# A change to a kernel

A Trainium2 kernel in raw Bass. Each change is traced through the code before it is run; then its result is given, and at the end why.

## The inputs

From the reference program:

~~~python
kernel_name = 'mk_vit_tower_cls_d1_tok_img256_84b0ac'
~~~

The reference program's inputs, by name, type and shape:

~~~text
x: float32 [16, 512, 512, 1]
cls_tok: float32 [1, 1, 256]
L0_tok_pos_emb: float32 [4096, 64]
L0_tok_dense_w: float32 [256, 256]
L0_tok_dense_b: float32 [256]
L0_attn_W_Q: float32 [256, 256]
L0_attn_W_K: float32 [256, 256]
L0_attn_W_V: float32 [256, 256]
L0_ffn_router_w: float32 [8, 256]
L0_ffn_w1: float32 [8, 256, 256]
L0_ffn_b1: float32 [8, 256]
L0_ffn_w2: float32 [8, 256, 256]
L0_ffn_b2: float32 [8, 256]
~~~

## The kernel

This version passes the check below. Parts that the changes do not touch are left out, as marked.

~~~python
from contextlib import ExitStack
import numpy as np
import concourse.bass as bass
from concourse import mybir
F32 = mybir.dt.float32
F32R = mybir.dt.float32r
U32 = mybir.dt.uint32
I32 = mybir.dt.int32
BF16 = mybir.dt.bfloat16
ALU = mybir.AluOpType
ACT = mybir.ActivationFunctionType
AX = mybir.AxisListType
P = 128
IMG, PATCH = 512, 16
B = 16
D = 256
KC = D // P
S = (IMG // PATCH) ** 2
TILES = 4
W = TILES * P
NJ = S // W
NB = B * NJ
E = 8
GAMMA = 0.96875
DECAY = GAMMA ** P
EPS = 1e-5
TOKENS = B * (S + 1)
DX = D + E
QKV = 2 * KC * D + KC * DX
REC = D + 16
AT_SHARE, AT_ROW = D, D + E
REGION = TOKENS + W
DUMMY = E
NX = (2 * TOKENS + E * (W - 1)) // W
STEPS = 4
NX = -(-NX // STEPS) * STEPS
MIN_X = -(-2 * TOKENS // W)
MOST = -(-TOKENS // W)
SCATTERS = 16 * 2 * TILES
ADDS = 16 * TILES
PADS = 16 * (NX - MIN_X + 2 + -(-(NX - MIN_X) // 2) + E)
def vit_kernel(nc, x_fm, pos_fm, dense_w, dense_b, bias_cols, cls_rows, wq, wk, wv, router_fm, w1, b1_fm, w2, b2,
               rope, mask, ident, iota, before, rows, cls_row, pad_row, starts, steps, numbers, adds_before, odd_rows, out):
    assert NX - MOST > 0
    records = nc.dram_tensor("records", [E * REGION + NX * W, REC], F32, kind="Internal").ap()
    top = ExitStack()
    with top:
        def sem(name):
            return top.enter_context(nc.semaphore(name))
        def wait(eng, s, value):
            if not isinstance(value, int) or value > 0:
                eng.wait_ge(s, value)
        def sb(name, shape, dt=F32):
            return top.enter_context(nc.sbuf_tensor(name, shape, dt))
        pair = [top.enter_context(nc.psum_tensor(f"pair{n}", [P, 2, 512], F32)) for n in range(4)]
        raw = sb("raw", [P, E, 2, KC, D])
        expert_of = sb("expert_of", [P, NX], I32)
        record_of = sb("record_of", [P, NX], I32)
        adds_due = sb("adds_due", [P, NX], I32)
        pad = sb("pad", [P, TILES, REC])
        ident_sb = sb("ident_sb", [P, P])
        scattered = [sem(f"scattered{j}") for j in range(NJ)]
        cls_scattered, pads_stored = sem("cls_scattered"), sem("pads_stored")
        arrivals = [(s, SCATTERS * B) for s in scattered] + [(cls_scattered, 32), (pads_stored, PADS)]
        phase1(nc, sem, wait, pair, raw, expert_of, record_of, pad, ident_sb, scattered, cls_scattered, pads_stored,
               records, x_fm, pos_fm, dense_w, dense_b, bias_cols, cls_rows,
               wq, wk, wv, router_fm, w1, w2, rope, mask, ident, iota, before, rows, cls_row, pad_row, starts, steps,
               numbers, adds_before, odd_rows, adds_due, out)
        phase2(nc, sem, wait, pair, raw, expert_of, record_of, adds_due, ident_sb, arrivals, records, b1_fm, b2, out)
def phase1(nc, sem, wait, pair, raw, expert_of, record_of, pad, ident_sb, scattered, cls_scattered, pads_stored,
           records, x_fm, pos_fm, dense_w, dense_b, bias_cols, cls_rows,
# ... lines 72 to 74 left out
    with ctx:
        def sb(name, shape, dt=F32):
            return ctx.enter_context(nc.sbuf_tensor(name, shape, dt))
# ... lines 78 to 127 left out
        def query_key(buf):
            return buf[:, 0:2 * KC * D].rearrange("p (m k n) -> p m k n", m=2, k=KC)
        def value(buf):
            return buf[:, 2 * KC * D:QKV].rearrange("p (k n) -> p k n", k=KC)
# ... lines 132 to 153 left out
        fuller = sb("fuller", [P, E, MOST])
        blocks_of = sb("blocks_of", [P, E])
        blocks_to = sb("blocks_to", [P, E])
        ones = sb("ones", [P, E])
        past, past_blocks = (buf[:, 0, :, :].rearrange("p a n -> p (a n)")[:, 0:NX * E]
                             .rearrange("p (x e) -> p x e", e=E) for buf in (by_cos, by_sin))
        short, early = (buf[:, 1, :, :].rearrange("p a n -> p (a n)")[:, 0:NB * E]
                        .rearrange("p (x e) -> p x e", e=E) for buf in (by_cos, by_sin))
        expert_f = sb("expert_f", [P, NX])
        skipped = sb("skipped", [P, NX])
        real_expert = sb("real_expert", [P, NX])
        stays = sb("stays", [P, NX])
        has_round = sb("has_round", [P, NX])
        adds_before_sb = sb("adds_before_sb", [P, NX])
        record_f = sb("record_f", [P, NX])
        end_of = sb("end_of", [P, E], I32)
        ends = sb("ends", [P, NB, E])
        odd_rows_sb = sb("odd_rows_sb", [P, TILES, REC - D], I32)
        full_at = sb("full_at", [P, E])
        last_at = sb("last_at", [P, E])
        first_block = sb("first_block", [P, E])
        last_block = sb("last_block", [P, E])
        clear = sb("clear", [P, E + 1])
        clear_step = sb("clear_step", [P, E])
        apart_x = sb("apart_x", [P, NX])
# ... lines 179 to 224 left out
        EARLY, LATE = 10 * 16, 12 * 16
        ROUTE = 9
        PLACE = 5
        def parity(j, d):
            return (j + d) % NJ
        def image(i, j, d):
            return i + (j + d) // NJ
        def lives(i, j, d):
            return not isinstance(i, int) or 0 <= NJ * i + j + d < NB
        def own(i, j, d=0):
            return NJ * i + j + d + 1
        def both(i, j, d=0):
            return own(i, j, d) + 1
        def states_through(i, j, d=0):
            last = NJ * TILES - 1
            return last * image(i, j, d) + (last if parity(j, d) == NJ - 1 else TILES * (parity(j, d) + 1))
        def state_tiles(j):
            return range(TILES - 1 if j == NJ - 1 else TILES)
        def wait_apart(eng, s, count):
            eng.wait_ge(s, count)
            eng.sem_inc(apart, 1)
        def first_turn(i, j):
            return isinstance(i, int) and i == j == 0
        def schedule(eng, turn):
            for i in range(2):
                for j in range(NJ):
                    turn(i, j)
            with eng.Fori(2, B - 1) as i:
                for j in range(NJ):
                    turn(i, j)
            for i in (B - 1, B):
                for j in range(NJ):
                    turn(i, j)
# ... lines 258 to 271 left out
            def load_x(i, j):
                wait(sp, x_hi_done, own(i, j, -1))
                wait(sp, x_lo_done, own(i, j, -1))
                sp.dma_start(x_sb[:, :, :], x_fm[bass.ds(NJ * i + j, 1)].rearrange("a p k t -> (a p) k t"))\
                    .then_inc(x_loaded, 16)
            def store_r(i, j):
                sp.wait_ge(r_done, both(i, j))
                sp.dma_start(out[bass.ds(i * (S + 1) + 1 + j * W, W)].rearrange("(c p) n -> p c n", p=P),
                             r_sb[:, j, :, :]).then_inc(r_stored[j], 16)
# ... lines 281 to 305 left out
            def turn(i, j):
                if lives(i, j, 2):
                    load_x(image(i, j, 2), j)
                if lives(i, j, -1):
                    store_r(image(i, j, -1), parity(j, -1))
# ... lines 311 to 322 left out
        def _(pe):
            def split_product(dst, x, w, x_stationary, low_ready=None):
                passes = [(k, 0, b) for k in range(KC) for b in (1, 0)] + [(k, 1, 0) for k in range(KC)]
                for n, (k, a, b) in enumerate(passes):
                    if a == 1 and k == 0 and low_ready:
                        low_ready()
                    lhs, rhs = (x[a](k), w[b](k)) if x_stationary else (w[b](k), x[a](k))
                    mm = pe.matmul(dst, lhs, rhs, start=(n == 0), stop=(n == len(passes) - 1))
                return mm
            def own_bank(buf_a, buf_b, c):
                return (buf_a if c < 2 else buf_b)[:, c % 2, 0:DX]
            def half_bank(buf, c, width=D):
                return buf[:, c // 2, (c % 2) * D:(c % 2) * D + width]
            def transpose_tiles(src, dst, ready, base, tiles, done):
                for k in range(KC):
                    for c in range(tiles):
                        if k == 0:
                            pe.wait_ge(ready, base + c + 1)
                        mm = pe.transpose(dst[:, k, c * P:(c + 1) * P], src[:, c, k * P:(k + 1) * P], ident_sb[:, :])
                    mm.then_inc(done, 1)
# ... lines 343 to 353 left out
            def transpose_a(i, j):
                wait(pe, h1_done, 2 * both(i, j, -2))
                pe.wait_ge(h0_done, 2 * own(i, j))
                for k in range(KC):
                    for c in range(TILES):
                        mm = pe.transpose(pair[3][:, k, c * P:(c + 1) * P], h0[:, j, c, k * P:(k + 1) * P],
                                          ident_sb[:, :])
                    mm.then_inc(at_mm, 1)
            def features(i, j, m):
                dst, done = ((pair[0], q_mm), (pair[1], k_mm))[m]
                x = (lambda k: a_hi[:, k, :]), (lambda k: a_lo[:, k, :])
                if m == 1:
                    wait(pe, z_done, states_through(i, j, -2) + 2 if lives(i, j, -1) else 0)
                    pe.wait_ge(a_hi_done, 2 * both(i, j))
                else:
# ... lines 369 to 372 left out
                for f in range(KC):
                    w = [lambda k, half=half: query_key(half)[:, m, k, f * P:(f + 1) * P]
                         for half in (qkv_hi, qkv_lo)]
                    low_ready = (lambda: pe.wait_ge(a_lo_done, 2 * both(i, j))) if m == 1 and f == 0 else None
                    split_product(dst[:, f, :], x, w, False, low_ready).then_inc(done, 1)
            def values(i, j):
                wait(pe, z_done, states_through(i, j, -1))
                for c in range(TILES):
                    x = [lambda k, half=half: half[:, k, c * P:(c + 1) * P] for half in (a_hi, a_lo)]
                    w = [lambda k, half=half: value(half)[:, k, :] for half in (qkv_hi, qkv_lo)]
                    mm = split_product(own_bank(pair[2], pair[3], c), x, w, True)
                    if c % 2:
                        mm.then_inc(v_mm, 1)
            def scores(i, j):
                pe.wait_ge(rope_done, 2 * own(i, j))
                wait(pe, h1_done, 2 * both(i, j, -1) if lives(i, j, -1) else 0)
                for c in range(TILES):
                    for k in range(KC):
# ... lines 391 to 402 left out
            def state_steps(i, j):
                for c in state_tiles(j):
                    if c == 1:
                        pe.wait_ge(p_done, own(i, j))
                        pe.wait_ge(placed, 1 if first_turn(i, j) else both(i, j, -2))
                    elif c == 3:
                        pe.wait_ge(z_done, states_through(i, j, -1) + 1)
# ... lines 410 to 430 left out
            def cls_logits():
                transpose_tiles(rec[:, 1, :, :], pair[0], normed, 0, 1, nt_mm)
                pe.wait_ge(nt_done, 2)
                for k in range(KC):
                    mm = pe.matmul(pair[0][:, 0, 0:E], nt_sb[:, k, :], router_sb[:, k, :], start=(k == 0),
                                   stop=(k == KC - 1))
                mm.then_inc(lg_mm, 1)
# ... lines 438 to 470 left out
            def router_columns(dst, turned):
                for k in range(KC):
                    for j in range(KC):
                        mm = pe.matmul(dst[:, k * E:(k + 1) * E], turned[:, j, k * P:(k + 1) * P], router_c[:, j, :],
                                       start=(j == 0), stop=(j == KC - 1))
                return mm
# ... lines 477 to 483 left out
            def position(part):
                for c in range(TILES):
                    at = (part * TILES + c) * P
                    for k in range(KC):
                        mm = pe.matmul(own_bank(pair[1], pair[2], c), pos_sb[:, k, at:at + P], dense_sb[:, k, :],
                                       start=(k == 0), stop=(k == KC - 1))
                mm.then_inc(posw_mm, 1)
# ... lines 491 to 528 left out
            def turn(i, j):
                if lives(i, j, 0):
                    features(i, j, 1)
                    values(i, j)
                if first_turn(i, j):
                    cls_logits()
                if lives(i, j, 0):
                    features(i, j, 0)
                if lives(i, j, -1):
                    retention(image(i, j, -1), parity(j, -1))
                if lives(i, j, 1):
                    project(image(i, j, 1), parity(j, 1))
                if first_turn(i, j):
                    pe.wait_ge(route, ROUTE)
                    pe.wait_ge(rope_mult, 1)
                    ranks(B)
                if lives(i, j, -2):
                    pe.wait_ge(route, ROUTE * both(i, j, -2))
                    pe.wait_ge(placed, both(i, j, -3))
                    if lives(i, j, -1):
                        pe.wait_ge(h1_done, 2 * both(i, j, -1))
                    else:
                        pe.wait_ge(z_done, (NJ * TILES - 1) * B)
                    ranks(P)
                if lives(i, j, 0):
                    scores(i, j)
                if lives(i, j, 1):
                    transpose_a(image(i, j, 1), parity(j, 1))
                if lives(i, j, 0):
                    state_steps(i, j)
# ... lines 559 to 561 left out
            def copy_banks(dst, src, need, count, done):
                for m in range(2):
                    act.wait_ge(need, count + m + 1)
                    act.activation(dst(m), src[:, m, :], ACT.Copy).then_inc(done, 1)
            def high_x(i, j):
                act.wait_ge(x_loaded, 16 * own(i, j))
                wait(act, h0_mm, 2 * own(i, j, -1))
                wait(act, x_lo_done, own(i, j, -1))
                act.activation(x_hi[:, :, :], x_sb[:, :, :], ACT.Copy).then_inc(x_hi_done, 1)
            def split_a(i, j):
                wait(act, q_mm, 2 * own(i, j, -1))
                copy_banks(lambda m: a_hi[:, m, :], pair[3], at_mm, 2 * both(i, j, -1), a_hi_done)
            def copy_v(i, j):
                wait(act, o_mm, 2 * own(i, j, -2))
                for m, buf in enumerate((pair[2], pair[3])):
                    act.wait_ge(v_mm, 2 * own(i, j, -1) + m + 1)
                    act.activation(v_sb[:, j, 2 * m:2 * m + 2, :], buf[:, :, 0:DX], ACT.Copy).then_inc(v_done, 1)
# ... lines 579 to 588 left out
            def second_norm(i, j):
                wait(act, scattered[j], SCATTERS * i)
                if isinstance(i, int) and i == j == 0:
                    act.wait_ge(cls_scattered, 32)
                act.wait_ge(shift_done, 2 * own(i, j))
                for c in range(TILES):
                    act.activation(rec[:, j, c, 0:D], h1[:, c, 0:D], ACT.Identity, bias=shift[:, c:c + 1],
                                   scale=rstd[1][:, c:c + 1]).then_inc(normed, 1)
            def residual(i, j):
                wait(act, r_stored[j], 16 * i)
                if isinstance(i, int) and i == j == 0:
                    act.wait_ge(cls_stored, 16)
                for c in range(TILES):
                    ins = act.activation(r_sb[:, j, c, :], h1[:, c, 0:D], ACT.Identity, bias=shift[:, c:c + 1],
                                         scale=keep[:, c:c + 1])
                ins.then_inc(r_done, 1)
            def exps(tiles, turn_no):
                act.wait_ge(below_done, turn_no + 1)
                act.activation(expo[:, 0:tiles, :], below[:, 0:tiles, :], ACT.Exp).then_inc(expo_done, 1)
# ... lines 608 to 634 left out
            def turn(i, j):
                if lives(i, j, 0):
                    copy_v(i, j)
                if first_turn(i, j):
                    exps(1, 0)
                if lives(i, j, -2):
                    exps(TILES, both(i, j, -3))
                if lives(i, j, 0):
                    copy_kt(i, j)
                if lives(i, j, 1):
                    split_a(image(i, j, 1), parity(j, 1))
                if lives(i, j, -1):
                    second_norm(image(i, j, -1), parity(j, -1))
                if lives(i, j, 2):
                    high_x(image(i, j, 2), j)
                if lives(i, j, -1):
                    residual(image(i, j, -1), parity(j, -1))
            schedule(act, turn)
        @block.vector
        def _(dve):
            def take_moments(which, src, tiles, turn_no):
                for c in range(tiles):
                    ins = dve.bn_stats(stats[which][:, c, :], src[:, c, 0:D])
                ins.then_inc(stats_done[which], 1)
                wait_apart(dve, stats_done[which], turn_no + 1)
                for c in range(tiles):
                    ins = dve.bn_aggr(moments[which][:, c, :], stats[which][:, c, :])
                ins.then_inc(moments_done[which], 1)
            def norm_cls(which, src, dst, scale, done):
                dve.wait_ge(moments_done[which], 1)
                dve.wait_ge(rstd_done[which], 1)
                dve.tensor_scalar(dst, src, moments[which][:, 0, 0:1], scale, ALU.subtract, ALU.mult).then_inc(done, 1)
            def add_position(i, j):
                wait(dve, h1_done, 2 * both(i, j, -2))
                for m, buf in enumerate((pair[0], pair[2])):
                    dve.wait_ge(h0_mm, 2 * own(i, j, -1) + m + 1)
                    at = j * TILES + 2 * m
                    dve.tensor_tensor(h0[:, j, 2 * m:2 * m + 2, :], buf[:, :, 0:DX], posw[:, at:at + 2, :], ALU.add)\
                        .then_inc(h0_done, 1)
            def first_moments(i, j):
                dve.wait_ge(h0_done, 2 * own(i, j))
                take_moments(0, h0[:, j, :, :], TILES, both(i, j, -1))
            def take_key_scale(i, j):
                dve.wait_ge(rstd_done[0], both(i, j))
                dve.tensor_tensor(key_scale[:, j, :], first_rstd[:, j, :], first_rstd[:, j, :], ALU.mult)\
                    .then_inc(scale_done, 1)
            def low_x(i, j):
                dve.wait_ge(x_hi_done, own(i, j))
                wait(dve, h0_mm, 2 * own(i, j, -1))
                dve.tensor_tensor(x_lo[:, :, :], x_sb[:, :, :], x_hi[:, :, :].bitcast(F32), ALU.subtract)\
                    .then_inc(x_lo_done, 1)
            def low_a(i, j):
                wait(dve, q_mm, 2 * own(i, j, -1))
                for m in range(2):
                    dve.wait_ge(a_hi_done, 2 * both(i, j, -1) + m + 1)
                    dve.tensor_tensor(a_lo[:, m, :], pair[3][:, m, :], a_hi[:, m, :].bitcast(F32), ALU.subtract)\
                        .then_inc(a_lo_done, 1)
            def rotate(i, j, m):
                src, mm, tables = ((pair[1], k_mm, 2), (pair[0], q_mm, 0))[m]
                wait(dve, rope_done, 2 * own(i, j, -1) - 1 + m)
                dve.wait_ge(mm, 2 * own(i, j))
                for dst, table in ((by_cos, tables), (by_sin, tables + 1)):
                    ins = dve.tensor_tensor(dst[:, m, :, :], src[:, :, :],
                                            rope_sb[:, table, j:j + 1, :].to_broadcast([P, 2, W]), ALU.mult)
                ins.then_inc(rope_mult, 1)
# ... lines 700 to 707 left out
            def states(i, j, tiles):
                for c in tiles:
# ... lines 710 to 713 left out
                    dve.scalar_tensor_tensor(z_sb[:, n + 1, :, :], z_sb[:, n, :, :], DECAY, pair[c % 3][:, :, 0:DX],
                                             ALU.mult, ALU.add).then_inc(z_done, 1)
            def after_retention(i, j):
                dve.wait_ge(r_done, both(i, j, -1))
# ... lines 718 to 725 left out
            def take_shift(i, j):
                dve.wait_ge(rstd_done[1], both(i, j))
                wait(dve, r_done, both(i, j, -1))
                dve.tensor_scalar(keep[:, :], rstd[1][:, :], 1.0, None, ALU.add).then_inc(shift_done, 1)
                dve.scalar_tensor_tensor(shift[:, :], moments[1][:, :, 0], -1.0, rstd[1][:, :], ALU.mult, ALU.mult)\
                    .then_inc(shift_done, 1)
            def take_logits(turn_no):
                dve.wait_ge(rstd_done[1], turn_no + 1)
                dve.tensor_tensor(lg[:, :, :], h1[:, :, D:DX], rstd[1][:, :].unsqueeze(2).to_broadcast([P, TILES, E]),
                                  ALU.mult).then_inc(lg_done, 1)
            def take_cls_logits():
                dve.wait_ge(lg_mm, 1)
                dve.tensor_copy(lg[:, 0, :], pair[0][:, 0, 0:E]).then_inc(cls_lg_done, 1)
                dve.wait_ge(cls_lg_done, 1)
                dve.tensor_copy(lg[:, 0, :], lg[:, 0, :]).then_inc(lg_done, 1)
            def router(tiles, turn_no, j):
                T = slice(0, tiles)
                shape = [P, tiles, E]
                landed = [ROUTE * turn_no]
                def step(ins):
                    ins.then_inc(route, 1)
                    landed[0] = landed[0] + 1
                def steps_landed():
                    dve.wait_ge(route, landed[0])
                wait_apart(dve, lg_done, turn_no + 1)
# ... lines 751 to 788 left out
            def keep_ends(i, j):
                dve.wait_ge(placed, both(i, j))
                dve.tensor_copy(ends[:, bass.ds(NJ * i + j, 1), :], free[:, :].unsqueeze(1))
# ... lines 792 to 800 left out
            def output_rows(i, j):
                dve.tensor_copy(rec[:, j, :, AT_ROW:AT_ROW + 1].bitcast(U32), rows_sb[:, j, :].unsqueeze(2))\
                    .then_inc(row_done, 1)
                dve.wait_ge(row_done, 2 * own(i, j, -1) + 1)
                dve.tensor_scalar(rows_sb[:, j, :], rows_sb[:, j, :], float(S + 1), None, ALU.add).then_inc(row_done, 1)
            dve.memset(mean_sb[:, :], 1.0 / D).then_inc(mean_set, 1)
            dve.memset(half[:, :], -0.5).then_inc(half_set, 1)
# ... lines 808 to 837 left out
            def add_bias(part):
                dve.wait_ge(posw_mm, part + 1)
                for m in range(2):
                    at = part * TILES + 2 * m
                    ins = dve.tensor_tensor(posw[:, at:at + 2, :], pair[1 + m][:, :, 0:DX],
                                            bias_sb[:, :].unsqueeze(1).to_broadcast([P, 2, DX]), ALU.add)
                ins.then_inc(posw_done, 1)
# ... lines 845 to 865 left out
            dve.wait_ge(cls_qkv, 3)
            dve.tensor_tensor(qk0, q0, k0, ALU.mult).then_inc(cls_score, 1)
            dve.wait_ge(cls_score, 1)
            dve.tensor_reduce(s0[:, :], qk0, AX.X, ALU.add).then_inc(cls_score, 1)
# ... lines 870 to 876 left out
            def turn(i, j):
                if lives(i, j, 1):
                    low_x(image(i, j, 1), parity(j, 1))
                if lives(i, j, 0):
                    rotate(i, j, 0)
                if lives(i, j, -2):
                    take_logits(both(i, j, -3))
                    wait(dve, scattered[j], SCATTERS * image(i, j, -2))
                    if isinstance(i, int) and i == 1 and j == 0:
                        dve.wait_ge(cls_scattered, 32)
                    router(TILES, both(i, j, -3), j)
                    output_rows(image(i, j, -2), j)
                if first_turn(i, j):
                    take_cls_logits()
                if lives(i, j, 0):
                    rotate(i, j, 1)
                    take_key_scale(i, j)
                if first_turn(i, j):
                    router(1, 0, 1)
                    take_ranks(0)
                    places(0, 1)
                if lives(i, j, -1):
                    after_retention(image(i, j, -1), parity(j, -1))
                if lives(i, j, 1):
                    add_position(image(i, j, 1), parity(j, 1))
                if lives(i, j, -2):
                    take_ranks(both(i, j, -3))
                    places(both(i, j, -3), j)
                if lives(i, j, 0):
                    masked(i, j)
                if lives(i, j, -1):
                    take_shift(image(i, j, -1), parity(j, -1))
                if lives(i, j, 0):
                    states(i, j, state_tiles(j)[:2])
                if lives(i, j, 1):
                    low_a(image(i, j, 1), parity(j, 1))
                if lives(i, j, 0):
                    states(i, j, state_tiles(j)[2:])
                if lives(i, j, -2):
                    keep_ends(image(i, j, -2), j)
                if lives(i, j, 1):
                    first_moments(image(i, j, 1), parity(j, 1))
            schedule(dve, turn)
            made = [0]
            def step(ins):
                ins.then_inc(table, 1)
                made[0] += 1
            def steps_landed():
                dve.wait_ge(table, made[0])
            def by_expert(buf, n):
                return buf[:, :].unsqueeze(1).to_broadcast([P, n, E])
# ... lines 928 to 946 left out
            step(dve.tensor_reduce(first_block[:, :], short[:, :, :].rearrange("p n e -> p e n"), AX.X, ALU.add))
            steps_landed()
            step(dve.tensor_reduce(last_block[:, :], early[:, :, :].rearrange("p n e -> p e n"), AX.X, ALU.add))
            steps_landed()
            step(dve.tensor_tensor(clear[:, 1:E], first_block[:, 1:], last_block[:, :E - 1], ALU.is_lt))
            step(dve.memset(clear[:, E:], 1.0))
            steps_landed()
            step(dve.tensor_tensor(clear_step[:, :], clear[:, 1:], clear[:, :E], ALU.subtract))
            steps_landed()
            step(dve.tensor_tensor(past[:, :, :], numbers_sb[:, :].unsqueeze(2).to_broadcast([P, NX, E]),
                                   by_expert(blocks_to, NX), ALU.is_ge))
            steps_landed()
            step(dve.tensor_reduce(expert_f[:, :], past[:, :, :], AX.X, ALU.add))
            step(dve.tensor_tensor(past_blocks[:, :, :], past[:, :, :], by_expert(blocks_of, NX), ALU.mult))
            steps_landed()
            step(dve.tensor_reduce(skipped[:, :], past_blocks[:, :, :], AX.X, ALU.add))
            steps_landed()
            step(dve.tensor_tensor(past_blocks[:, :, :], past[:, :, :], by_expert(clear_step, NX), ALU.mult))
            steps_landed()
            step(dve.tensor_reduce(apart_x[:, :], past_blocks[:, :, :], AX.X, ALU.add))
            step(dve.tensor_tensor(skipped[:, :], numbers_sb[:, :], skipped[:, :], ALU.subtract))
            steps_landed()
            step(dve.tensor_scalar(skipped[:, :], skipped[:, :], float(W), None, ALU.mult))
            steps_landed()
            step(dve.scalar_tensor_tensor(record_f[:, :], expert_f[:, :], float(REGION), skipped[:, :], ALU.mult,
                                          ALU.add))
            step(dve.tensor_scalar(real_expert[:, :], expert_f[:, :], float(E - 1), None, ALU.min))
            step(dve.tensor_tensor(stays[:, 1:], expert_f[:, 1:], expert_f[:, :NX - 1], ALU.is_equal))
            step(dve.tensor_scalar(has_round[:, :], adds_before_sb[:, :], float(ADDS), None, ALU.is_gt))
            steps_landed()
            step(dve.tensor_tensor(stays[:, 1:], stays[:, 1:], apart_x[:, 1:], ALU.max))
            steps_landed()
            step(dve.tensor_tensor(stays[:, 1:], stays[:, 1:], has_round[:, 1:], ALU.mult))
            steps_landed()
            step(dve.scalar_tensor_tensor(stays[:, 1:], stays[:, 1:], -float(ADDS), adds_before_sb[:, 1:], ALU.mult,
                                          ALU.add))
            steps_landed()
            step(dve.tensor_copy(adds_due[:, 1:], stays[:, 1:]))
            step(dve.tensor_copy(record_of[:, :], record_f[:, :]))
            step(dve.tensor_copy(expert_of[:, :], real_expert[:, :]))
            steps_landed()
        @block.gpsimd
        def _(pool):
            def inverse_deviation(which, tiles, turn_no, dst):
                wait_apart(pool, moments_done[which], turn_no + 1)
                pool.tensor_scalar(var_eps[which][:, 0:tiles], moments[which][:, 0:tiles, 1], EPS, None, ALU.add)\
                    .then_inc(var_done[which], 1)
                pool.wait_ge(var_done[which], turn_no + 1)
                pool.tensor_tensor(dst[:, 0:tiles], var_eps[which][:, 0:tiles], half[:, 0:tiles], ALU.pow)\
                    .then_inc(rstd_done[which], 1)
            def rotate(i, j, m):
                if m == 1:
                    wait(pool, o_mm, 2 * own(i, j, -2))
                    dst = q_sb[:, j, :, :]
                else:
                    wait(pool, kt_mm, 2 * own(i, j, -1))
                    dst = k_sb[:, :, :]
                pool.wait_ge(rope_mult, 2 * own(i, j, -1) + m + 1)
                pool.tensor_tensor(dst[:, 0, :], by_cos[:, m, 0, :], by_sin[:, m, 1, :], ALU.subtract)
                pool.tensor_tensor(dst[:, 1, :], by_cos[:, m, 1, :], by_sin[:, m, 0, :], ALU.add)\
                    .then_inc(rope_done, 1)
            def scatter(i, j, tiles):
                wait_apart(pool, row_done, 2 * own(i, j, -1) + 1)
                wait_apart(pool, place_steps, PLACE * both(i, j))
                for c in tiles:
                    for n in range(2):
                        pool.indirect_dma_start(
                            records, bass.IndirectOffsetOnAxis(ap=place_of[:, j, n, c:c + 1], axis=0),
                            rec[:, j, c, :], None).then_inc(scattered[j], 16)
            pool.wait_ge(half_set, 1)
            inverse_deviation(0, 1, 0, first_rstd[:, 1, :])
            pool.wait_ge(split_hi, 1)
            pool.tensor_tensor(qkv_lo[:, :], qkv_sb, qkv_hi[:, :].bitcast(F32), ALU.subtract).then_inc(qkv_split, 1)
            inverse_deviation(0, TILES, 1, first_rstd[:, 0, :])
            inverse_deviation(1, 1, 0, rstd[1])
            pool.wait_ge(normed, 1)
            pool.tensor_tensor(r_sb[:, 1, 0, :], h1[:, 0, 0:D], rec[:, 1, 0, 0:D], ALU.add).then_inc(r_done, 1)
            def turn(i, j):
                if lives(i, j, 0):
                    rotate(i, j, 0)
                if lives(i, j, 0):
                    rotate(i, j, 1)
                if first_turn(i, j):
                    pool.wait_ge(place_steps, PLACE)
                    for n in range(2):
                        pool.indirect_dma_start(records, bass.IndirectOffsetOnAxis(ap=place_of[0:B, 1, n, 0:1], axis=0),
                                                rec[0:B, 1, 0, :], None).then_inc(cls_scattered, 16)
                if lives(i, j, -3):
                    scatter(image(i, j, -3), parity(j, -3), range(TILES // 2, TILES))
                if lives(i, j, -1):
                    inverse_deviation(1, TILES, both(i, j, -2), rstd[1])
                if lives(i, j, -2):
                    scatter(image(i, j, -2), j, range(TILES // 2))
                if lives(i, j, 1):
                    inverse_deviation(0, TILES, both(i, j, 0), first_rstd[:, parity(j, 1), :])
            schedule(pool, turn)
            scatter(B - 1, NJ - 1, range(TILES // 2, TILES))
def phase2(nc, sem, wait, pair, raw, expert_of, record_of, adds_due, ident_sb, arrivals, records, b1_fm,
           b2, out):
    ctx = ExitStack()
    with ctx:
        def sb(name, shape, dt=F32):
            return ctx.enter_context(nc.sbuf_tensor(name, shape, dt))
        SIDE = 2 * KC * D
# ... lines 1051 to 1060 left out
        y_full = sb("y_full", [P, TILES, D])
        g_hi = sb("g_hi", [P, 2, KC, W], F32R)
        g_lo = sb("g_lo", [P, 2, KC, W], F32R)
        apart = sem("apart_p2")
        small_in, w_hi_done = sem("small_in"), sem("w_hi_done")
        w_lo_done, w_lo_pool = sem("w_lo_done"), sem("w_lo_pool")
        x_loaded = [sem(f"records_in{n}") for n in range(STEPS)]
        t_mm, x_hi_done, x_lo_done = sem("t_mm"), sem("x_hi_done"), sem("x_lo_done")
        w1_here, share_here = sem("w1_here"), sem("share_here")
        h_mm, gelu_done, g_hi_done, g_lo_done = sem("h_mm"), sem("gelu_done"), sem("g_hi_done"), sem("g_lo_done")
        y_mm, y_full_done, y_done = sem("y_mm"), sem("y_full_done"), sem("y_done")
        added = [sem(f"added{n}") for n in range(STEPS)]
        POOLS = 5
        def w_lo(eng, n):
            e, m = n // 2, n % 2
            half = m * SIDE + KC * D
            eng.wait_ge(w_hi_done, n + 1)
            return eng.tensor_tensor(every[:, e, half:half + KC * D], raw[:, e, m, :, :].rearrange("p k n -> p (k n)"),
                                     every[:, e, m * SIDE:half].bitcast(F32), ALU.subtract)
        def hidden(j):
            return pair[1 + 2 * (j % 2)]
        def own(i, j, d=0):
            return STEPS * i + j + d + 1
        def lives(i, j, d):
            return not isinstance(i, int) or 0 <= STEPS * i + j + d < NX
        def at(i, j, d):
            return i + (j + d) // STEPS, (j + d) % STEPS
        def expert(eng, i, j):
            return nc.values_load(expert_of[0:1, bass.ds(STEPS * i + j, 1)], engines=[eng.engine], min_val=0,
                                  max_val=E - 1)
        def schedule(eng, turn):
            for j in range(STEPS):
                turn(0, j)
            with eng.Fori(1, NX // STEPS - 1) as i:
                for j in range(STEPS):
                    turn(i, j)
            for j in range(STEPS):
                turn(NX // STEPS - 1, j)
        block = ctx.enter_context(nc.Block())
        @block.sync
        def _(sp):
            def load(i, j):
                wait(sp, t_mm, 2 * own(i, j, -STEPS))
                wait(sp, share_here, own(i, j, -STEPS))
                first = nc.values_load(record_of[0:1, bass.ds(STEPS * i + j, 1)], engines=[sp.engine], min_val=0,
                                       max_val=E * REGION + (NX - 1) * W)
                sp.dma_start(x_in[:, j, :, :], records[bass.ds(first, W)].rearrange("(p c) n -> p c n", p=P))\
                    .then_inc(x_loaded[j], 16)
            for dst, src in ((b2_sb[:, :, :], b2), (b1_sb[:, :, :], b1_fm)):
                sp.dma_start(dst, src).then_inc(small_in, 16)
            for s, count in arrivals:
                sp.wait_ge(s, count)
            for j in range(STEPS):
                load(0, j)
            def turn(i, j):
                if lives(i, j, STEPS):
                    load(*at(i, j, STEPS))
            schedule(sp, turn)
            for j in range(STEPS):
                sp.wait_ge(added[j], ADDS * (NX // STEPS))
        @block.tensor
        def _(pe):
            def transposes(i, j):
                pe.wait_ge(x_loaded[j], 16 * (i + 1))
                wait(pe, x_lo_done, 2 * own(i, j, -1))
                for k in range(KC):
                    for c in range(TILES):
                        mm = pe.transpose(pair[0][:, k, c * P:(c + 1) * P], x_in[:, j, c, k * P:(k + 1) * P],
                                          ident_sb[:, :])
                    mm.then_inc(t_mm, 1)
            def first(i, j):
                o = j % 2
                pe.wait_ge(w1_here, own(i, j))
                pe.wait_ge(x_hi_done, 2 * own(i, j))
                pe.wait_ge(x_lo_done, 2 * own(i, j))
                wait(pe, g_lo_done, 2 * own(i, j, -2))
                w = w1_sb[:, o, :].rearrange("p (h k n) -> p h k n", h=2, k=KC)
                for f in range(KC):
                    n = 0
                    for k in range(KC):
                        for h, x in ((1, x_hi), (0, x_lo), (0, x_hi)):
                            mm = pe.matmul(hidden(j)[:, f, :], w[:, h, k, f * P:(f + 1) * P], x[:, o, k, :],
                                           start=(n == 0), stop=(n == 3 * KC - 1))
                            n += 1
                    mm.then_inc(h_mm, 1)
            def second(i, j):
                o = j % 2
                e = expert(pe, i, j)
                pe.wait_ge(g_lo_done, 2 * own(i, j))
                wait(pe, y_full_done, 2 * own(i, j, -1))
                for c in range(TILES):
                    dst = pair[2][:, c // 2, (c % 2) * D:(c % 2) * D + D]
                    n = 0
                    for k in range(KC):
                        for x, h in ((g_hi, 1), (g_lo, 0), (g_hi, 0)):
                            part = SIDE + (h * KC + k) * D
                            w = every[:, bass.ds(e, 1), part:part + D].rearrange("p a n -> p (a n)")
                            mm = pe.matmul(dst, x[:, o, k, c * P:(c + 1) * P], w, start=(n == 0),
                                           stop=(n == 3 * KC - 1))
                            n += 1
                    if c % 2:
                        mm.then_inc(y_mm, 1)
            transposes(0, 0)
            pe.wait_ge(w_lo_done, 2 * E - POOLS)
            pe.wait_ge(w_lo_pool, POOLS)
            transposes(0, 1)
            first(0, 0)
            def turn(i, j):
                if lives(i, j, 2):
                    transposes(*at(i, j, 2))
                if lives(i, j, 1):
                    first(*at(i, j, 1))
                second(i, j)
            schedule(pe, turn)
        @block.scalar
        def _(act):
            def high_x(i, j):
                wait(act, h_mm, 2 * own(i, j, -2))
                for k in range(KC):
                    act.wait_ge(t_mm, 2 * own(i, j, -1) + k + 1)
                    act.activation(x_hi[:, j % 2, k, :], pair[0][:, k, :], ACT.Copy).then_inc(x_hi_done, 1)
            def take_w1(i, j):
                e = expert(act, i, j)
                wait(act, h_mm, 2 * own(i, j, -2))
                act.sem_inc(apart, 1)
                act.activation(w1_sb[:, j % 2, :], every[:, bass.ds(e, 1), 0:SIDE].rearrange("p a n -> p (a n)")
                               .bitcast(F32), ACT.Copy).then_inc(w1_here, 1)
            def gelu(i, j):
                e = expert(act, i, j)
                for f in range(KC):
                    act.wait_ge(h_mm, 2 * own(i, j, -1) + f + 1)
                    act.activation(hidden(j)[:, f, :], hidden(j)[:, f, :], ACT.Gelu,
                                   bias=b1_sb[:, bass.ds(e, 1), f:f + 1].rearrange("p a n -> p (a n)"))\
                        .then_inc(gelu_done, 1)
            def high_g(i, j):
                wait(act, y_mm, 2 * own(i, j, -2))
                for f in range(KC):
                    act.wait_ge(gelu_done, 2 * own(i, j, -1) + f + 1)
                    act.activation(g_hi[:, j % 2, f, :], hidden(j)[:, f, :], ACT.Copy).then_inc(g_hi_done, 1)
            def weigh(i, j):
                act.wait_ge(share_here, own(i, j))
                wait(act, added[j], ADDS * i)
                for c in range(TILES):
                    if c % 2 == 0:
                        act.wait_ge(y_full_done, 2 * own(i, j, -1) + c // 2 + 1)
                    ins = act.activation(y_sb[:, j, c, :], y_full[:, c, :], ACT.Copy, scale=share[:, j, c:c + 1])
                ins.then_inc(y_done, 1)
            for e in range(E):
                for m in range(2):
                    act.activation(every[:, e, m * SIDE:m * SIDE + KC * D],
                                   raw[:, e, m, :, :].rearrange("p k n -> p (k n)"), ACT.Copy).then_inc(w_hi_done, 1)
            act.wait_ge(small_in, 16 * 2)
            high_x(0, 0)
            act.wait_ge(w_lo_done, 2 * E - POOLS)
            act.wait_ge(w_lo_pool, POOLS)
            take_w1(0, 0)
            take_w1(0, 1)
            high_x(0, 1)
            gelu(0, 0)
            high_g(0, 0)
            def turn(i, j):
                if lives(i, j, 2):
                    high_x(*at(i, j, 2))
                    take_w1(*at(i, j, 2))
                if lives(i, j, -1):
                    weigh(*at(i, j, -1))
                if lives(i, j, 1):
                    gelu(*at(i, j, 1))
                    high_g(*at(i, j, 1))
            schedule(act, turn)
            weigh(NX // STEPS - 1, STEPS - 1)
        @block.vector
        def _(dve):
            def low_x(i, j):
                wait(dve, h_mm, 2 * own(i, j, -2))
                for k in range(KC):
                    dve.wait_ge(x_hi_done, 2 * own(i, j, -1) + k + 1)
                    dve.tensor_tensor(x_lo[:, j % 2, k, :], pair[0][:, k, :], x_hi[:, j % 2, k, :].bitcast(F32),
                                      ALU.subtract).then_inc(x_lo_done, 1)
            def take_share(i, j):
                e = expert(dve, i, j)
                dve.wait_ge(x_loaded[j], 16 * (i + 1))
                wait(dve, y_done, own(i, j, -STEPS))
                wait(dve, added[j], ADDS * i)
                dve.sem_inc(apart, 1)
                dve.tensor_copy(share[:, j, :].unsqueeze(2), x_in[:, j, :, bass.ds(AT_SHARE + e, 1)])
                dve.tensor_copy(row_of[:, j, :].unsqueeze(2), x_in[:, j, :, AT_ROW:AT_ROW + 1].bitcast(U32))\
                    .then_inc(share_here, 1)
            def low_g(i, j):
                o = j % 2
                wait(dve, y_mm, 2 * own(i, j, -2))
                for f in range(KC):
                    dve.wait_ge(g_hi_done, 2 * own(i, j, -1) + f + 1)
                    dve.tensor_tensor(g_lo[:, o, f, :], hidden(j)[:, f, :], g_hi[:, o, f, :].bitcast(F32),
                                      ALU.subtract).then_inc(g_lo_done, 1)
            def add_b2(i, j):
                e = expert(dve, i, j)
                wait(dve, y_done, own(i, j, -1))
                for m in range(2):
                    dve.wait_ge(y_mm, 2 * own(i, j, -1) + m + 1)
                    dve.tensor_tensor(y_full[:, 2 * m:2 * m + 2, :], pair[2][:, m, :].rearrange("p (c n) -> p c n", n=D),
                                      b2_sb[:, bass.ds(e, 1), :].to_broadcast([P, 2, D]), ALU.add)\
                        .then_inc(y_full_done, 1)
            for n in range(POOLS, 2 * E):
                w_lo(dve, n).then_inc(w_lo_done, 1)
            dve.wait_ge(small_in, 16 * 2)
            low_x(0, 0)
            dve.wait_ge(w_lo_done, 2 * E - POOLS)
            dve.wait_ge(w_lo_pool, POOLS)
            low_x(0, 1)
            take_share(0, 0)
            low_g(0, 0)
            def turn(i, j):
                if lives(i, j, -1):
                    add_b2(*at(i, j, -1))
                if lives(i, j, 2):
                    low_x(*at(i, j, 2))
                if lives(i, j, 1):
                    low_g(*at(i, j, 1))
                    take_share(*at(i, j, 1))
            schedule(dve, turn)
            add_b2(NX // STEPS - 1, STEPS - 1)
        @block.gpsimd
        def _(pool):
            for n in range(POOLS):
                w_lo(pool, n).then_inc(w_lo_pool, 1)
            def turn(i, j):
                if lives(i, j, -2):
                    pool.wait_ge(added[(j - 2) % STEPS], ADDS * (at(i, j, -2)[0] + 1))
                if lives(i, j, -1):
                    due = nc.values_load(adds_due[0:1, bass.ds(STEPS * i + j, 1)], engines=[pool.engine], min_val=1,
                                         max_val=ADDS * (NX // STEPS))
                    pool.wait_ge(added[(j - 1) % STEPS], due)
                pool.wait_ge(y_done, own(i, j))
                pool.sem_inc(apart, 1)
                for c in range(TILES):
                    pool.indirect_dma_start(
                        out, bass.IndirectOffsetOnAxis(ap=row_of[:, j, c:c + 1], axis=0),
                        y_sb[:, j, c, :], None, compute_op=ALU.add).then_inc(added[j], 16)
            schedule(pool, turn)
_INS = ("x_fm", "pos_fm", "dense_w", "dense_b", "bias_cols", "cls_rows", "wq", "wk", "wv", "router_fm", "w1", "b1_fm", "w2",
        "b2", "rope", "mask", "ident", "iota", "before", "rows", "cls_row", "pad_row", "starts", "steps", "numbers",
        "adds_before", "odd_rows")
def _patches(img):
    n, g = img.shape[0], IMG // PATCH
    return img.reshape(n, g, PATCH, g, PATCH).transpose(0, 2, 4, 1, 3).reshape(n, D, S)
def _tables():
    inv_freq = (np.float32(1.0) / np.float32(10000.0) ** (np.arange(0, D, 2, dtype=np.float32) / np.float32(D)))
    angle = (inv_freq[:, None] * np.arange(1, S + 1, dtype=np.float32)[None, :]).astype(np.float64)
    at = np.arange(S) % P
    grow, fall = GAMMA ** (at + 1.0), GAMMA ** (P - 1.0 - at)
    rope = np.stack([np.cos(angle) * grow, np.sin(angle) * grow, np.cos(angle) * fall, np.sin(angle) * fall], axis=1)
    j, i = np.arange(P)[:, None], np.arange(P)[None, :]
    mask = np.where(j <= i, GAMMA ** -float(P), 0.0)
    t = np.arange(P)
    f32 = np.float32
    return {
        "rope": rope.reshape(P, 4, NJ, W).astype(np.float32),
        "mask": mask.astype(np.float32),
        "ident": np.eye(P, dtype=np.float32),
        "iota": np.broadcast_to(np.arange(E, dtype=np.float32), (P, E)),
        "before": np.stack([t[:, None] < t[None, :], np.ones((P, P))], axis=1).astype(f32),
        "rows": (1 + np.arange(NJ)[:, None] * W + np.arange(TILES)[None, :] * P + t[:, None, None]).astype(f32),
        "cls_row": ((t % B) * (S + 1)).astype(f32)[:, None],
        "pad_row": (TOKENS + np.arange(W).reshape(P, TILES)).astype(f32),
        "starts": np.broadcast_to(np.arange(E, dtype=f32) * REGION, (P, E)),
        "steps": np.broadcast_to(np.arange(MOST, dtype=f32) * W, (P, MOST)),
        "numbers": np.broadcast_to(np.arange(NX, dtype=f32), (P, NX)),
        "odd_rows": np.where(np.arange(REC - D) == AT_ROW - D,
                             TOKENS + W + np.arange(W).reshape(P, TILES, 1), 0).astype(np.int32),
        "adds_before": np.broadcast_to(((np.arange(NX) - 1) // STEPS + 1).astype(f32) * ADDS, (P, NX)),
    }
def kernel(**inputs):
    import numpy as _np
    import concourse.bacc as _bacc
    from concourse import mybir as _mybir
    from concourse.bass_utils import run_bass_kernel_spmd as _run
    a = {k: _np.asarray(v) for k, v in inputs.items()}
    halves = _np.concatenate([_np.arange(0, D, 2), _np.arange(1, D, 2)])
    x = _patches(a["x"].reshape(B, IMG, IMG)).reshape(B, KC, P, NJ, W).transpose(0, 3, 2, 1, 4).reshape(NB, P, KC, W)
    g = IMG // 8
    pos = a["L0_tok_pos_emb"].reshape(g, g, 8, 8).transpose(0, 2, 1, 3).reshape(1, IMG, IMG)
    given = {
        "x_fm": x,
        "pos_fm": _patches(pos)[0].reshape(KC, P, S).transpose(1, 0, 2),
        "dense_w": a["L0_tok_dense_w"],
        "bias_cols": _np.broadcast_to(a["L0_tok_dense_b"].reshape(KC, P).T[:, :, None], (P, KC, P)),
        "dense_b": _np.broadcast_to(a["L0_tok_dense_b"], (P, D)),
        "cls_rows": _np.broadcast_to(a["cls_tok"].reshape(1, D), (P, D)),
        "wq": a["L0_attn_W_Q"][:, halves],
        "wk": a["L0_attn_W_K"][:, halves],
        "wv": a["L0_attn_W_V"],
        "router_fm": a["L0_ffn_router_w"].T.reshape(KC, P, E).transpose(1, 0, 2),
        "w1": a["L0_ffn_w1"],
        "b1_fm": a["L0_ffn_b1"].reshape(E, KC, P).transpose(2, 0, 1),
        "w2": a["L0_ffn_w2"],
        "b2": _np.broadcast_to(a["L0_ffn_b2"], (P, E, D)),
        **_tables(),
    }
    nc = _bacc.Bacc("TRN2", target_bir_lowering=False, num_devices=1)
    arrays, args = {}, {}
    for name in _INS:
        v = _np.ascontiguousarray(given[name])
        arrays[name] = v
        args[name] = nc.dram_tensor(name, v.shape, _mybir.dt.from_np(v.dtype), kind="ExternalInput").ap()
    out = nc.dram_tensor("out", (TOKENS + 2 * W, D), _mybir.dt.float32, kind="ExternalOutput").ap()
    vit_kernel(nc, out=out, **args)
    r = _run(nc, [arrays], core_ids=[0])
    return r.results[0]["out"][:TOKENS].reshape(B, S + 1, D)
~~~

## The check

Each version is built for the chip and then run in the instruction-level simulator with its race detector on. The run must end, and the outputs must be finite and agree with the reference within bounds. A version can fail by a data race, a semaphore race, a deadlock, NaN or inf, wrong values, a read of memory that it has not written, or a refusal by the build. The simulator fills memory that was never written with NaN and refuses most reads of bytes that still belong to an earlier tile.

## Change 1, to the kernel above

~~~diff
--- before.py
+++ after.py
@@ -163,7 +163,6 @@
         skipped = sb("skipped", [P, NX])
         real_expert = sb("real_expert", [P, NX])
         stays = sb("stays", [P, NX])
-        has_round = sb("has_round", [P, NX])
         adds_before_sb = sb("adds_before_sb", [P, NX])
         record_f = sb("record_f", [P, NX])
         end_of = sb("end_of", [P, E], I32)
@@ -972,16 +971,13 @@
                                           ALU.add))
             step(dve.tensor_scalar(real_expert[:, :], expert_f[:, :], float(E - 1), None, ALU.min))
             step(dve.tensor_tensor(stays[:, 1:], expert_f[:, 1:], expert_f[:, :NX - 1], ALU.is_equal))
-            step(dve.tensor_scalar(has_round[:, :], adds_before_sb[:, :], float(ADDS), None, ALU.is_gt))
             steps_landed()
             step(dve.tensor_tensor(stays[:, 1:], stays[:, 1:], apart_x[:, 1:], ALU.max))
-            steps_landed()
-            step(dve.tensor_tensor(stays[:, 1:], stays[:, 1:], has_round[:, 1:], ALU.mult))
             steps_landed()
             step(dve.scalar_tensor_tensor(stays[:, 1:], stays[:, 1:], -float(ADDS), adds_before_sb[:, 1:], ALU.mult,
                                           ALU.add))
             steps_landed()
-            step(dve.tensor_copy(adds_due[:, 1:], stays[:, 1:]))
+            step(dve.tensor_scalar(adds_due[:, 1:], stays[:, 1:], 1.0, None, ALU.max))
             step(dve.tensor_copy(record_of[:, :], record_f[:, :]))
             step(dve.tensor_copy(expert_of[:, :], real_expert[:, :]))
             steps_landed()
~~~

### Trace

1. Hunks in order.
   - Hunk 1 drops the SBUF tensor `has_round`, [P, NX] fp32.
   - Hunk 2 drops the `ALU.is_gt` step that filled it.
   - It also drops the multiply of `stays[:, 1:]` by it, with one `steps_landed()`.
   - It replaces the `tensor_copy` into `adds_due[:, 1:]` by a `tensor_scalar` with 1.0 and `ALU.max`. The semaphore `table` is touched through `step`.

2. Name and space. The printed uses of `has_round` were its allocation, its write and the multiply, and all three go. SBUF use shrinks by NX*4 bytes per partition, so no space question arises.

3. The `table` counts. `step` increments `table` and raises `made[0]`; `steps_landed` waits for `made[0]`. Two fewer steps lower both sides together. The waits of `steps_landed` come from the running count, so no constant is left stale in them.

4. Does the removed wait leave a hazard on `stays`? The chain is now: `is_equal` writes `stays`; wait; `ALU.max` with `apart_x` in place; wait; `scalar_tensor_tensor` in place; wait; the new `tensor_scalar` reads it. A VectorE read after write needs a semaphore even on one engine, and each link keeps a `steps_landed()`. The removed wait served only the removed multiply. `adds_before_sb` is still read, and its load lies in the lines left out, as before.

5. Legality of the new write. `stays` is fp32 in SBUF and `adds_due` is I32 in SBUF, with one fp32 immediate. The values are small whole numbers, far below 2^24, so the conversion is exact. Column 0 is unwritten in both versions, and turn (0, 0) fails `lives(i, j, -1)`, so it is never loaded.

6. Values by hand. ADDS = 16*4 = 64 and `adds_before[x]` = ((x-1)//4 + 1)*64: 0 for x=0, 64 for x=1..4, 128 for x=5..8.
   - Before, x=1..4: `has_round` is 64 > 64, false, so due = 64 whatever `stays` held.
   - After, x=1..4 with stays=1: 64-64 = 0, raised to 1. With stays=0: 64.
   - x=5..8 with stays=1: 128-64 = 64 in both versions. With stays=0: 128 in both.
   - The last trips have `has_round` = 1 too, so only x=1..4 change.

7. Is stays=1 reached for x=1..4? There are 2*16400 = 32800 routed records over 8 experts, about 4100 each, or roughly eight or nine blocks of 512. With anything like balanced routing, x=0..4 all belong to expert 0 and `expert_f[x]` equals `expert_f[x-1]`. Thus due = 1 is taken on the ordinary inputs.

8. Is 1 acceptable to the load? `values_load(... min_val=1, max_val=ADDS * (NX // STEPS))` admits it, so the bounds do not object.

9. What meets the wait? At x=1, `pool.wait_ge(added[(j - 1) % STEPS], due)` waits for `added[0]` >= 1. The increments on `added[0]` by then are those of x=0: four `indirect_dma_start` calls, each `.then_inc(added[j], 16)`, started with no wait between them. The total is 64, and nothing earlier has raised `added[0]`. The value 1 therefore needs one increment out of four. Can only one particular DMA supply it? The Trainium skill's DMA page says that two DMAs through one engine are not ordered and that nothing orders them over the 16 engines. So any of the four can finish first and release the wait.

10. Compare the other rounds. At x=5 with stays=1 the wait is `added[0]` >= 64 while x=4 is in flight on the same slot. Those first 64 were already demanded at x=2 by `pool.wait_ge(added[(j - 2) % STEPS], ADDS * (at(i, j, -2)[0] + 1))`: j=2, slot 0, 64. The value was met before x=4 issued, so x=4's increments cannot meet it. At x=1 no such prior wait on slot 0 exists. The same holds at x=2 for slot 1, at x=3 for slot 2 and at x=4 for slot 3, each first used one turn earlier.

11. Do the data races follow too? With stays=1, blocks x-1 and x carry one expert, whose real records name different tokens; an accumulate onto another row does not overlap. Blocks x-2 and older are still waited for in full. In later rounds the same pair already runs together. Hence no overlapping row of `out` is shown, and the final values would hold.

12. Hang? `added[0]` reaches 64 regardless, so a wait for 1 ends. The later waits, in `weigh`, `take_share` and the closing sync loop, still ask for whole multiples of 64.

13. Weighing. The arithmetic, the `table` chain and the operands close. What remains is the partial wait at x=1..4: a threshold of 1 on a semaphore that four unordered DMAs raise by 16 each, so different increments can meet it. It depends on the detector judging such a wait even though nothing is consumed behind it, which leaves some chance of a pass. The forecast is a semaphore race on `added[0]` at pool turn 1.

Verdict before the run: it fails with a semaphore race (chance of passing: 30 in 100).

### Result

The version failed with a semaphore race.

~~~text
SemaphoreRace: Pool (I-6919) waits for semaphore $203 added0 >= 1, which can be met by Pool (I-6897) (incremented it to 16) and also by Pool (I-6906) (incremented it to 64): on hardware the wait may pass after either.
~~~

## Trying a fix

Steps 6 and 9 found it: `added0 >= 1` at I-6919 is the floor of 1.0, which I-6897 (to 16) or I-6906 (to 64) can meet. The floor must be one slot's full count, `float(ADDS)`; that one line serves x=1..4.

~~~diff
--- before.py
+++ after.py
@@ -978,5 +978,5 @@
                                           ALU.add))
             steps_landed()
-            step(dve.tensor_scalar(adds_due[:, 1:], stays[:, 1:], 1.0, None, ALU.max))
+            step(dve.tensor_scalar(adds_due[:, 1:], stays[:, 1:], float(ADDS), None, ALU.max))
             step(dve.tensor_copy(record_of[:, :], record_f[:, :]))
             step(dve.tensor_copy(expert_of[:, :], real_expert[:, :]))
~~~

With the floor at 64, x=1..4 wait for 64 whatever `stays` holds, and x>=5 already has at least 64, so every loaded value equals that of the passing kernel, still without `has_round`. Only an immediate changes: no count on `table`, no space and no dtype moves. The conversion into `adds_due` already ran. The first round no longer overlaps same-expert blocks, as in the passing kernel. Little risk remains. Chance of passing: 96 in 100.

The patched version passed the check.

The pass confirms that a floor of `float(ADDS)` removes the partial wait. The patch takes the overlap of blocks x-1 and x out of x=1..4, more order than step 11 found needed, but keeps the loss of `has_round`. The patched version was not run on a chip.

## Why change 1 failed

An increment that a wait did not count is safe when it is ordered after the wait, or after the increments that the wait counted. At x=1 those of block 0's four increments that the wait does not count are ordered after neither, since all four are issued before the wait and, by the Trainium skill's DMA page, not ordered among themselves.

In the first kernel `has_round` forced `stays` to 0 for x=1..4, so `due` was all 64. Likely only the checker objects to the value 1: by step 11, which rests partly on left-out lines, blocks 0 and 1 need no order between them.

The trace in hindsight. The forecast was right, and step 9 decided it. Step 10 explains why x=5 is safe: its 64 was already awaited at x=2. Step 11 is too wide where it says that with `stays` at 1 the two blocks carry one expert: `ALU.max` with `apart_x` can also set `stays` to 1 for blocks of different experts. The forecast does not rest on that. Step 5's "Column 0 is unwritten in both versions" and step 7's block order rest partly on left-out lines. Step 11 guesses the uniqueness of rows, since `places` and `ranks` are not printed. The result settles the doubt in step 13, whether the detector objects to a wait that guards nothing. It also confirms that `stays` is 1 at x=1 on these inputs, though not by which of the two routes. The pass of the patched version agrees with step 6: only x=1..4 had changed.

To carry over. When a change lets a computed wait threshold fall below one full batch of a semaphore's unordered DMA increments, check that every increment the wait does not count is ordered after the wait or after the increments that it counts, as the earlier wait at x=2 ensures for x=5; a "no wait" value of 1 on a fresh semaphore is not neutral to the checker.
